# A change to a kernel

A Trainium2 kernel in raw Bass for eight cores. Each change is traced through the code before it is run; then its result is given, and at the end why.

## The inputs

From the reference program:

~~~python
kernel_name = 'mk_adj_seq_d1_adj_r2_938e06'
~~~

The reference program's inputs, by name, type and shape, before any split over the cores:

~~~text
x: float32 [4096, 128]
adj: int32 [4096, 4096]
L0_gnn_w_qkv: float32 [128, 384]
L0_gnn_w_proj: float32 [128, 128]
L0_gnn_b_proj: float32 [128]
L0_gnn_w1: float32 [128, 512]
L0_gnn_b1: float32 [512]
L0_gnn_w2: float32 [512, 128]
L0_gnn_b2: float32 [128]
L0_gnn_g1: float32 [128]
L0_gnn_be1: float32 [128]
L0_gnn_g2: float32 [128]
L0_gnn_be2: float32 [128]
~~~

## The kernel

This version passes the check below. Parts that the changes do not touch are left out, as marked.

~~~python
from contextlib import ExitStack
import numpy as np
import concourse.bass as bass
from concourse import mybir
ALU = mybir.AluOpType
ACT = mybir.ActivationFunctionType
AX = mybir.AxisListType
F32 = mybir.dt.float32
BF16 = mybir.dt.bfloat16
F16 = mybir.dt.float16
I32 = mybir.dt.int32
U32 = mybir.dt.uint32
CORES = 8
P = 128
BANK = 512
# ... lines 16 to 41 left out
H, A, B, C, E = range(5)
TILES = [Rows(10, 0, True), Rows(22, 11, True, 8), Rows(10, 26, False, 2), Rows(9, 37, True, 2), Rows(9, 40, False, 2)]
SLOTS = 50
LIGHT = [A, B, C, E]
# ... lines 46 to 48 left out
PIECES = {H: [(0, 11)], A: [(11, 18), (18, 26), (26, 34)], B: [(26, 34), (34, 37)], C: [(37, 40), (40, 47)],
          E: [(40, 47), (47, 50)]}
TABLE_TILES = 32
RAW = TABLE_TILES
HEAVY_TILES = 11
TABLE_GROUPS = 8
GROUPS = [list(range(4 * q, 4 * q + 4)) for q in range(TABLE_GROUPS)] + [[32, 33, 34], [35, 36, 37, 38], [39, 40, 41, 42]]
RAW_GATHERS = [(1, 3), (3, 7), (7, 11)]
BANKS_FILLED = [[i] for i in range(4)] + [g[u:u + 2] for g in GROUPS[1:TABLE_GROUPS] for u in (0, 2)] + [
# ... lines 58 to 66 left out
def graph_layer(nc, table, own_x, own_adj, heavy_adj, own_edges, w_qkv, w_proj, w1, w2, norm, b1_cols, biases, out):
    D = table.shape[1]
    N = FOLDS * POSITIONS
# ... lines 70 to 75 left out
    GROUP = BANK // P
    CHUNKS = N // BANK
    PAIRS = 2
    assert D == P and FF == BANK and own_adj.shape[0] == len(LIGHT) * P
# ... lines 80 to 86 left out
    with ExitStack() as ctx:
        def sb(name, shape, dt=F32):
            return ctx.enter_context(nc.sbuf_tensor(name, shape, dt))
        def psum(name, banks=1):
            return ctx.enter_context(nc.psum_tensor(name, [P, banks * BANK], F32))
# ... lines 92 to 116 left out
        position = sb("position", [1, 2 * BANK], F16)
        ones_half = sb("ones_half", [1, P], F16)
        ones_bf = sb("ones_bf", [1, P], BF16)
        fold_bit = sb("fold_bit", [P, FOLDS], I32)
        fold_gap = sb("fold_gap", [P, FOLDS], I32)
        part = sb("part", [P, 1], I32)
        part_fold = sb("part_fold", [P, 1], I32)
        part_half = sb("part_half", [P, 1], I32)
        first_row = sb("first_row", [P, 1], I32)
        part_first = sb("part_first", [P, 1], I32)
        part_turn = sb("part_turn", [P, 1], I32)
# ... lines 128 to 130 left out
        x_raw = sb("x_raw", [P, HEAVY_TILES, D])
        x_t = [sb(f"x_t{b}", [P, BANK]) for b in range(2)]
        kv = sb("kv", [P, SLOTS, 2 * D])
# ... lines 134 to 139 left out
        adj_sb = [sb(f"adj_sb{b}", [P, N], I32) for b in range(2)]
# ... lines 141 to 143 left out
        cand = sb("cand", [P, MAX_CANDS], I32)
        spread = sb("spread", [P, MAX_CANDS, FOLDS], I32)
        spread_rest = sb("spread_rest", [P, MAX_CANDS * FOLDS], I32)
        found = [sb(f"found{t}", [P, 8 * r.rounds]) for t, r in enumerate(TILES)]
        index = sb("index", [P, SLOTS], U32)
        found_either = sb("found_either", [P, SLOTS])
        far_if_none = sb("far_if_none", [P, SLOTS])
        far = sb("far", [P, 1])
        own_edges_sb = sb("own_edges_sb", [P, len(TILES)], I32)
        worst = sb("worst", [P, WORST])
        worst_of_row = sb("worst_of_row", [P, 1])
        too_many = sb("too_many", [P, 1])
        dense_needed = sb("dense_needed", [1, 1], I32)
        def parts(whole):
            used = [0]
            def part_of(*shape):
                size = int(np.prod(shape))
                taken = whole[:, used[0]:used[0] + size]
# ... lines 162 to 171 stand in the diff
                over_x(TILES[B].all, SUMMED), over_x(TILES[C].all, SUMMED), sb("prod_e", [P, TILES[E].all, SUMMED])[:]]
        s_raw = [sb(f"s_raw{t}", [P, r.all, HEADS]) for t, r in enumerate(TILES)]
        slot_bias = [sb(f"slot_bias{t}", [P, r.all]) for t, r in enumerate(TILES)]
        s_msk = [sb(f"s_msk{t}", [P, r.all, HEADS]) for t, r in enumerate(TILES)]
        s_max = sb("s_max", [P, len(TILES), HEADS])
        heavy_max = sb("heavy_max", [HEADS, HEAVY])
        heavy_max_wide = sb("heavy_max_wide", [HEADS, P])
        inv_sum = sb("inv_sum", [P, 2, HEADS])
        attn = sb("attn", [P, 2, D])
        attn_t = sb("attn_t", [P, 2, P])
        x2 = [sb(f"x2_{b}", [P, 2, D]) for b in range(2)]
        e_stat6 = sb("e_stat6", [P, 2, 6])
        e_mean_var = sb("e_mean_var", [P, 2, 2])
# ... lines 185 to 189 left out
        over_kv = parts(kv[:].rearrange("p s d -> p (s d)"))
        over_adj = parts(adj_sb[1][:].bitcast(F32))
        scores = over_kv(KEY_TILES, D)
        h_t = over_kv(N)
        q_t = over_kv(BANK)
        x_nrm = [over_kv(GROUP, D) for _ in range(2)]
        x_group = [over_kv(GROUP, D) for _ in range(2)]
# ... lines 197 to 218 left out
        ps_vb = ps_c[:, BANK:BANK + 1]
# ... lines 220 to 222 left out
        ps_f = [ps_kv[1][:, 0:2 * P], ps_kv[3][:, 0:2 * P], ps_c[:, 0:2 * P], ps_c[:, BANK:BANK + 2 * P]]
# ... lines 224 to 231 left out
        weights_in = sem("weights_in")
        heavy_adj_in = sem("heavy_adj_in")
        own_edges_in = sem("own_edges_in")
        heavy_x_in = sem("heavy_x_in")
        adj_in = [[sem(f"adj_in{s}_{half}") for half in range(2)] for s in range(len(LIGHT))]
        x_in = [sem(f"x_in{q}") for q in range(TABLE_GROUPS)]
        raw_in = [sem(f"raw_in{n}") for n in range(len(RAW_GATHERS))]
        kv_stored = [sem(f"kv_stored{q}") for q in range(TABLE_GROUPS)]
# ... lines 240 to 242 left out
        cols_made = sem("cols_made")
# ... lines 244 to 247 left out
        positions_made = sem("positions_made")
# ... lines 249 to 261 left out
        ring_clear = sem("ring_clear")
# ... lines 263 to 271 left out
        marked = [sem(f"marked{s}") for s in range(len(LIGHT))]
# ... lines 273 to 279 left out
        index_made = sem("index_made")
# ... lines 281 to 348 left out
        WEIGHT_LOADS = 5
        COLS = 6
# ... lines 351 to 357 left out
        ps_o = ps_c[:, 0:BANK]
        ps_unpacked = ps_c[:, BANK:BANK + P]
        warm_up = x_t[0][:].bitcast(BF16)[:, 0:BANK]
        def tokens(i):
            return x_sb[:, i, :] if i < TABLE_TILES else x_raw[:, i - RAW, :]
        def kept_keys_values(i):
            if i < 4:
                return kv[:, TILES[LIGHT[i]].own, :]
            if i < TABLE_TILES:
                return stage[:, (i // 4 - 1) % STAGES, i % 4, :]
            return kv[:, i - RAW, :]
        def kept_query(i):
            return queries[:, LIGHT[i] if i < 4 else H, :]
        def wait_tokens(engine, q):
            if q < TABLE_GROUPS:
                engine.wait_ge(x_in[q], 16)
            else:
                if q == TABLE_GROUPS:
                    engine.wait_ge(heavy_x_in, 16)
                first, last = RAW_GATHERS[q - TABLE_GROUPS]
                engine.wait_ge(raw_in[q - TABLE_GROUPS], 16 * (last - first))
        def halves(t):
            n = TILES[t].all
            return [(0, n // 2), (n // 2, n)]
        block = ctx.enter_context(nc.Block())
        @block.sync
        def _(sp):
            adj_tiles = own_adj.rearrange("(t p) n -> t p n", p=P)
            out_pairs = out.rearrange("(i b p) d -> i p b d", b=2, p=P)
            def rows_of_group(of, q, first_rows):
                at = first_rows[q // 2] + q % 2 * BANK
                rows = of[at:at + BANK, :]
                return rows.rearrange("(t p) d -> p t d", p=P) if q == 0 else rows.rearrange("(p t) d -> p t d", p=P)
# ... lines 391 to 396 stand in the diff
                sp.dma_start(adj_sb[s % 2][:, cols], adj_tiles[s][:, cols]).then_inc(adj_in[s][half], 16)
            def store_table(q):
                sp.wait_ge(kv_kept, banks_of(q)[-1] + 1)
                if q == 0:
                    for i in range(4):
                        sp.dma_start(rows_of_group(kv_dram, 0, [POSITIONS * k for k in range(FOLDS)])[:, i, :], kept_keys_values(i)).then_inc(kv_stored[0], 16)
                else:
                    sp.dma_start(rows_of_group(kv_dram, q, [POSITIONS * k for k in range(FOLDS)]), stage[:, (q - 1) % STAGES]).then_inc(kv_stored[q], 16)
            sp.dma_start(heavy_adj_sb, heavy_adj).then_inc(heavy_adj_in, 16)
            load_x(0)
            sp.dma_start(w_qkv_sb[:], w_qkv).then_inc(w_qkv_in, 16)
# ... lines 408 to 421 stand in the diff
            sp.dma_start(w1_sb[:], w1).then_inc(weights_in, 16)
            sp.dma_start(w2_sb[:], w2.rearrange("(b p) d -> p b d", p=P)).then_inc(weights_in, 16)
            sp.dma_start(b1_cols_sb[:], b1_cols).then_inc(weights_in, 16)
            sp.dma_start(bias_rows[:], biases).then_inc(weights_in, 16)
            def store(n, i):
                sp.wait_ge(e_y_made, n + 1)
                sp.dma_start(out_pairs[i], x2[n % 2][:]).then_inc(y_stored[n % 2], 16)
            def wait_stores(steps):
                for b in range(2):
                    sp.wait_ge(y_stored[b], 16 * (steps // 2))
            for i in range(PAIRS):
                store(i, i)
            wait_stores(PAIRS)
            sp.wait_ge(flag_made, 1)
            with sp.If(sp.value_load(dense_needed[0:1, 0:1], min_val=0, max_val=P) > 0):
                def load_x(g):
                    if g >= 2:
                        sp.wait_ge(f_normed, g - 1)
                    at = (POSITIONS << (g // 2)) + g % 2 * BANK
                    sp.dma_start(x_group[g % 2], table[at:at + BANK, :].rearrange("(t p) d -> p t d", p=P)
                                 ).then_inc(f_x_in[g % 2], 16)
                def load_tile(s):
                    if s >= 1:
                        sp.wait_ge(f_marked, s)
                    sp.dma_start(adj_sb[0][:], adj_tiles[s]).then_inc(f_adj_in, 16)
                for g in range(CHUNKS):
                    load_x(g)
                for s in range(len(LIGHT)):
# ... lines 450 to 454 left out
        def _(pool):
# ... lines 456 to 460 left out
            nc.gpsimd.iota(heavy_rest.bitcast(I32), [[1, BANK]], base=0, channel_multiplier=0).then_inc(part_made, 1)
            nc.gpsimd.memset(eps_col[:], EPS).then_inc(cols_made, 1)
            nc.gpsimd.memset(masked_col[:], MASKED).then_inc(cols_made, 1)
# ... lines 464 to 471 left out
            nc.gpsimd.affine_select(out=heavy_place[:, 1:HEAVY], in_=heavy_place[:, 1:HEAVY],
                                    compare_op=ALU.not_equal, fill=0.0, base=PARTS - FIRST_PARTS - PARTS,
                                    pattern=[[-PARTS, HEAVY - 1]], channel_multiplier=1).then_inc(places_made, 1)
            nc.gpsimd.memset(heavy_place[0:1, 0:1], 0.0).then_inc(places_made, 1)
            nc.gpsimd.iota(position_int, [[1, 2 * BANK]], base=0, channel_multiplier=0).then_inc(positions_counted, 1)
# ... lines 477 to 481 left out
            ins.then_inc(cols_made, 1)
# ... lines 483 to 495 left out
            nc.gpsimd.affine_select(out=off_diagonal[:], in_=off_diagonal[:], compare_op=ALU.not_equal, fill=0.0,
                                    base=0, pattern=[[-1, P]], channel_multiplier=1).then_inc(cols_made, 1)
            nc.gpsimd.memset(zero_col[:], 0.0).then_inc(cols_made, 1)
            nc.gpsimd.memset(ones_bf[:], 1.0).then_inc(cols_made, 1)
            def gather_tokens(j):
                n = next(n for n, (first, last) in enumerate(RAW_GATHERS) if first <= j < last)
                pool.indirect_dma_start(x_raw[:, j, :], None, table,
                                        bass.IndirectOffsetOnAxis(ap=index[:, j:j + 1], axis=0),
                                        bounds_check=TABLE_ROWS - 1, oob_is_err=False).then_inc(raw_in[n], 16)
            def gather(n):
                for j in range(*GATHERS[n]):
                    pool.indirect_dma_start(kv[:, j, :], None, kv_dram,
                                            bass.IndirectOffsetOnAxis(ap=index[:, j:j + 1], axis=0),
                                            bounds_check=N - 1, oob_is_err=False).then_inc(kv_in[n], 16)
            nc.gpsimd.memset(x_raw[:, 1:, :], 0.0).then_inc(raw_clear, 1)
            pool.wait_ge(raw_clear, 1)
            pool.wait_ge(index_made, 1)
            for j in range(*TILES[H].near):
                gather_tokens(j)
                if j == TILES[H].near[0]:
                    nc.gpsimd.memset(heavy_rows[:, HEAVY:], 0.0).then_inc(sums_made, 1)
                    nc.gpsimd.memset(heavy_rows[:, 0:HEAVY], 1.0).then_inc(const_step, 1)
                    nc.gpsimd.memset(ones_col[:], 1.0).then_inc(sums_made, 1)
                    nc.gpsimd.memset(ones_row[:], 1.0).then_inc(sums_made, 1)
                    nc.gpsimd.affine_select(out=light_ident[:], in_=ident[:], compare_op=ALU.is_ge, fill=0.0,
                                            base=-HEAVY, pattern=[[0, P]], channel_multiplier=1).then_inc(sums_made, 1)
                if j == TILES[H].near[0] + 1:
                    pool.wait_ge(const_step, 6)
                    nc.gpsimd.affine_select(out=heavy_rows[:, 0:HEAVY], in_=heavy_rows[:, 0:HEAVY],
                                            compare_op=ALU.is_ge, fill=0.0, base=PARTS - FIRST_PARTS,
                                            pattern=[[-PARTS, HEAVY]], channel_multiplier=1).then_inc(const_step, 1)
                    pool.wait_ge(const_step, 7)
                    nc.gpsimd.affine_select(out=heavy_rows[:, 0:HEAVY], in_=heavy_rows[:, 0:HEAVY],
                                            compare_op=ALU.is_ge, fill=0.0, base=FIRST_PARTS - 1,
# ... lines 530 to 538 stand in the diff
                pool.wait_ge(kv_stored[q], 64 if q == 0 else 16)
            gather(0)
            gather(1)
            pool.wait_ge(index_made, 4)
            gather(2)
            gather(3)
            pool.wait_ge(index_made, 5)
            gather(4)
            pool.wait_ge(index_made, 7)
            gather(5)
            gather(6)
            nc.gpsimd.memset(big_ident[:], 0.0).then_inc(const_step, 1)
            nc.gpsimd.memset(head_mask[:], 1.0).then_inc(const_step, 1)
# ... lines 552 to 566 left out
        def _(pe):
            pe.wait_ge(warm_up_made, 1)
            for _ in range(WARM_UPS):
                nc.tensor.matmul(ps_c[:, 0:BANK], warm_up[:, 0:P], warm_up, start=True, stop=True)
# ... lines 571 to 600 left out
            def codes(s):
                pe.wait_ge(marked[s], 2)
                pe.wait_ge(others_made, s + 1)
                if s >= 1:
                    pe.wait_ge(cands_found, sum(TILES[LIGHT[n]].chunks for n in range(s)))
                weights = light_fold_weights if s == 0 else fold_weights
                marks, at = nonzero[s % 2], s * P
                for bank in range(2):
                    cols = slice(bank * BANK, (bank + 1) * BANK)
                    nc.tensor.matmul(ps_c[:, cols], ones_half[:], position[:, cols], start=True, stop=False)
                    for k in range(1, FOLDS):
                        first = k * POSITIONS + bank * BANK
                        nc.tensor.matmul(ps_c[:, cols], weights[:, k, :], marks[:, first:first + BANK],
                                         start=False, stop=False)
                    if bank == 0:
                        if at > 0:
                            nc.tensor.matmul(ps_c[:, 0:at], weights[:, 0, :], marks[:, 0:at], start=False, stop=False)
                        if at + P < BANK:
                            nc.tensor.matmul(ps_c[:, at + P:BANK], weights[:, 0, :], marks[:, at + P:BANK],
                                             start=False, stop=False)
                        mm = nc.tensor.matmul(ps_c[:, at:at + P], weights[:, 0, :], others[s % 2][:],
                                              start=False, stop=True)
                    else:
                        mm = nc.tensor.matmul(ps_c[:, cols], weights[:, 0, :], marks[:, BANK:2 * BANK],
                                              start=False, stop=True)
                    mm.then_inc(codes_ready, 1)
            def share_heavy_max():
                pe.wait_ge(s_max_made, 1)
                nc.tensor.transpose(ps_max[0:HEADS, :], s_max[:, H, :], ident[:]).then_inc(heavy_max_turned, 1)
# ... lines 630 to 632 left out
            def sum_slots(t, weights, first=True, last=True, which=(0, 1)):
                pair, row = (0, 0) if t in (H, A) else (LIGHT.index(t) // 2, LIGHT.index(t) % 2)
                for half in which:
                    pe.wait_ge(weighted_made, 2 * t + half + 1)
                    for j in range(*halves(t)[half]):
# ... lines 638 to 651 left out
            def tail_project_start(n):
                if n == 1:
                    pe.wait_ge(attn_made, 1)
                if n >= PAIRS:
                    pe.wait_ge(e_x2_made, n)
                    pe.wait_ge(e_y_made, n)
                nc.tensor.matmul(ps_proj(n), ones_row[:], bias_rows[:, 0:D].unsqueeze(1).broadcast_to([1, 2, D]),
                                 start=True, stop=False)
                for b in range(2):
                    if n < PAIRS:
                        nc.tensor.matmul(ps_proj(n)[:, b * P:(b + 1) * P], value_bias[:].broadcast_to([P, P]),
                                         w_proj_sb[:], start=False, stop=False)
                    nc.tensor.matmul(ps_proj(n)[:, b * P:(b + 1) * P], ident[:], x_sb[:, 2 * (n % PAIRS) + b, :],
                                     start=False, stop=False)
# ... lines 666 to 676 left out
            def tail_out_bias(n):
                pe.wait_ge(e_x2_made, n + 1)
                nc.tensor.matmul(ps_out(n), ones_row[:], bias_rows[:, D:2 * D].unsqueeze(1).broadcast_to([1, 2, D]),
                                 start=True, stop=False)
# ... lines 681 to 690 left out
            def tail_out(n):
                for f in range(FB):
                    pe.wait_ge(e_gelu_made, FB * n + f + 1)
                    for b in range(2):
                        mm = nc.tensor.matmul(ps_out(n)[:, b * P:(b + 1) * P], gelu[:, f, b * P:(b + 1) * P],
                                              w2_sb[:, f, :], start=False, stop=(f == FB - 1 and b == 1))
                mm.then_inc(e_ff2_ready, 1)
            def dense_layout():
# ... lines 699 to 715 left out
                nc.tensor.matmul(ps_kv[2][:], w_qkv_sb[:, 0:D], h_t[:, 0:BANK], start=True, stop=True
# ... lines 717 to 725 left out
            def dense_scores(k):
                pe.wait_ge(d_q_fold_kept, k + 1)
                for c in range(CHUNKS):
                    if c >= BANKS:
                        pe.wait_ge(d_scores_kept, k * CHUNKS + c - BANKS + 1)
                    cols = slice(c * BANK, (c + 1) * BANK)
                    nc.tensor.matmul(ps_d[c % BANKS], pick[:].rearrange("p h r -> p (h r)"), nonzero[0][:, cols],
                                     start=True, stop=False)
                    nc.tensor.matmul(ps_d[c % BANKS], minus_big[:], ones_bf[:, 0:1].broadcast_to([1, BANK]),
# ... lines 735 to 752 left out
                mm.then_inc(d_out_ready, 1)
            def dense_unpack(k, i, first, last):
                pe.wait_ge(d_packed, k + 1)
                nc.tensor.matmul(ps_unpacked, place[:, PLACE - i * PACK:PLACE - i * PACK + P],
                                 packed.rearrange("p h d -> p (h d)"), start=first, stop=last
                                 ).then_inc(d_unpacked, 1)
            pe.wait_ge(ident_made, 2)
            turn(0)
            centre_weights()
            turn(1)
            pe.wait_ge(w_kept, 2)
            project(0)
            turn_value_bias()
# ... lines 766 to 772 stand in the diff
                    codes(0)
            turn(9)
            project(8)
# ... lines 776 to 808 stand in the diff
            with pe.If(pe.value_load(dense_needed[0:1, 0:1], min_val=0, max_val=P) > 0):
                pe.wait_ge(dense_consts_made, DENSE_CONSTS)
                dense_layout()
                for s in range(len(LIGHT)):
                    pe.wait_ge(f_marked, s + 1)
                    pe.wait_ge(f_place_made, 1)
                    for i in range(PACKS):
                        k = s * PACKS + i
                        if i == 0 and s >= 1:
                            pe.wait_ge(d_attn_made, s)
                            pe.wait_ge(e_gelu_made, FB * (PAIRS + s // 2))
                            pe.wait_ge(e_x2_made, PAIRS + s // 2)
                        dense_fold(k)
# ... lines 822 to 824 left out
                    if s % 2 == 1:
# ... lines 826 to 828 left out
                        tail_project_start(n)
                        tail_project(n)
                        tail_turn_norm(n)
                        tail_out_bias(n)
                        tail_feed(n, range(FB))
                        tail_out(n)
        @block.scalar
        def _(act):
# ... lines 837 to 847 left out
            def keep(q):
                act.wait_ge(rstd_made, q + 1)
                if STAGES < q < TABLE_GROUPS:
# ... lines 851 to 868 left out
            def mark(s, half):
                act.wait_ge(adj_in[s][half], 16)
                if s >= 2:
                    act.wait_ge(codes_ready, 2 * (s - 1))
                cols = slice(half * HALF, (half + 1) * HALF)
                nc.scalar.activation(nonzero[s % 2][:, cols], adj_sb[s % 2][:, cols].bitcast(U32), ACT.Sign
                                     ).then_inc(marked[s], 1)
            def slot_exp(t):
                act.wait_ge(s_sub_made, t + 1)
                nc.scalar.activation(prod[t][:, :, D:], s_msk[t][:], ACT.Exp, scale=SCALE).then_inc(p_made, 1)
# ... lines 879 to 885 left out
                nc.scalar.activation(e_log[:], e_mean_var[:, :, 1], ACT.Ln, bias=eps_col[:]).then_inc(e_log_made, 1)
                act.wait_ge(e_log_made, n + 1)
                nc.scalar.activation(e_rstd[:], e_log[:], ACT.Exp, scale=-0.5).then_inc(e_rstd_made, 1)
            def tail_h2(n):
                act.wait_ge(e_norm_turned, n + 1)
                if n >= 1:
                    act.wait_ge(e_ff1_ready, FB * n)
                nc.scalar.activation(h2_t[:], ps_norm, ACT.Identity, bias=norm_cols[:, 3:4],
                                     scale=norm_cols[:, 2:3]).then_inc(e_h2_made, 1)
            def tail_gelu(n):
                if n >= 1:
                    act.wait_ge(e_ff2_ready, n)
                for f in range(FB):
# ... lines 899 to 904 stand in the diff
            act.wait_ge(norm_in, 16)
            nc.scalar.activation(w_scaled[:], w_qkv_sb[:], ACT.Identity, scale=norm_cols[:, 0:1]
                                 ).then_inc(w_scaled_made, 1)
            keep_turned(0)
            keep_weights()
            keep_turned(1)
            act.wait_ge(cols_made, COLS)
            deviation(0)
            keep(0)
            deviation(1)
            for q in range(1, TABLE_GROUPS):
                if q + 1 < TABLE_GROUPS:
                    keep_turned(q + 1)
                    deviation(q + 1)
                if q == 3:
                    act.wait_ge(w_ready, 3)
                    nc.scalar.copy(value_bias[:], ps_vb).then_inc(value_bias_kept, 1)
                keep(q)
            keep_turned(8)
            deviation(8)
            keep_turned(9)
            keep(8)
            keep_turned(10)
            deviation(9)
# ... lines 929 to 952 stand in the diff
            tail_h2(1)
            tail_gelu(1)
            act.wait_ge(flag_made, 1)
            with act.If(act.value_load(dense_needed[0:1, 0:1], min_val=0, max_val=P) > 0):
                nc.scalar.preload_act_table_set(EXP_LN)
                for g in range(CHUNKS):
                    act.wait_ge(f_stats_made, g + 1)
                    if g >= 1:
                        act.wait_ge(f_normed, g)
                    nc.scalar.activation(log_var[:, 0:GROUP], mean_var[:, 0:GROUP, 1], ACT.Ln, bias=eps_col[:]
                                         ).then_inc(f_log_made, 1)
                    act.wait_ge(f_log_made, g + 1)
                    nc.scalar.activation(rstd[:, 0:GROUP], log_var[:, 0:GROUP], ACT.Exp, scale=-0.5
                                         ).then_inc(f_rstd_made, 1)
                    act.wait_ge(f_turned, g + 1)
                    nc.scalar.activation(h_t[:, g * BANK:(g + 1) * BANK], ps_t[0][:], ACT.Identity,
# ... lines 969 to 976 left out
                for s in range(len(LIGHT)):
# ... lines 978 to 997 left out
        def _(dve):
            nc.vector.memset(warm_up, 0.0).then_inc(warm_up_made, 1)
            def place_heavy_parts():
# ... lines 1001 to 1018 left out
                nc.vector.tensor_scalar(heavy_place, heavy_rest.bitcast(I32), heavy_step[:], heavy_base[:],
                                        ALU.mult, ALU.add).then_inc(places_made, 1)
            def mark(s, half):
                dve.wait_ge(adj_in[s][half], 16)
                cols = slice(half * HALF, (half + 1) * HALF)
                nc.vector.tensor_scalar(nonzero[s % 2][:, cols], adj_sb[s % 2][:, cols], 0.0, None, ALU.not_equal
                                        ).then_inc(marked[s], 1)
            def leave_out_own(s):
                dve.wait_ge(marked[s], 2)
                if s >= 2:
                    dve.wait_ge(codes_ready, 2 * (s - 1))
                nc.vector.tensor_tensor(others[s % 2][:], nonzero[s % 2][:, s * P:(s + 1) * P], off_diagonal[:], ALU.mult
                                        ).then_inc(others_made, 1)
# ... lines 1032 to 1044 left out
            def in_slots(t):
                slots = TILES[t].slots
                return found[t][:, 0:slots] if t in (H, A, C) else found[t][:, slots - 1::-1]
            def rows_at(slots, found_a, found_b=None, least=0.0):
# ... lines 1049 to 1060 left out
                nc.vector.tensor_tensor(index[:, cols], found_a, far_if_none[:, cols], ALU.max).then_inc(index_made, 1)
# ... lines 1062 to 1070 left out
            def search_heavy():
                dve.wait_ge(heavy_adj_in, 16)
                dve.wait_ge(places_made, 3)
                nc.vector.scalar_tensor_tensor(heavy_codes, heavy_adj_sb, 0.0, heavy_place, ALU.not_equal, ALU.mult
                                               ).then_inc(heavy_coded, 1)
                dve.wait_ge(heavy_coded, 1)
                find(H, heavy_codes, heavy_rest, 0.0)
                dve.wait_ge(round_found, rounds_before(H + 1))
                rows_at(TILES[H].near, in_slots(H), None, float(POSITIONS))
                note_bias(H, float(POSITIONS))
                nc.vector.tensor_scalar(worst[:, WORST_AT[H]:WORST_AT[H] + 1], found[H][:, TILES[H].slots:TILES[H].slots + 1],
                                        float(POSITIONS), None, ALU.subtract).then_inc(worst_noted, 1)
            def search(s):
                t = LIGHT[s]
                r = TILES[t]
                before = sum(TILES[n].chunks for n in LIGHT[:s])
                for c in range(r.chunks):
                    dve.wait_ge(codes_ready, 2 * s + (c + 1 if r.chunks == 2 else 2))
                    codes = ps_c[:, c * BANK:(c + 1) * BANK] if r.chunks == 2 else ps_c[:, c::r.chunks]
                    nc.vector.max(cand[:, 8 * c:8 * c + 8], codes).then_inc(cands_found, 1)
                dve.wait_ge(cands_found, before + r.chunks)
                nc.vector.tensor_tensor(spread[:, 0:r.cands, :],
                                        cand[:, 0:r.cands].unsqueeze(2).broadcast_to([P, r.cands, FOLDS]),
                                        fold_bit[:].unsqueeze(1).broadcast_to([P, r.cands, FOLDS]), ALU.bitwise_and
                                        ).then_inc(spread_made, 1)
                dve.wait_ge(spread_made, 2 * s + 1)
                nc.vector.tensor_tensor(spread[:, 0:r.cands, :], spread[:, 0:r.cands, :],
                                        fold_gap[:].unsqueeze(1).broadcast_to([P, r.cands, FOLDS]), ALU.subtract
                                        ).then_inc(spread_made, 1)
                dve.wait_ge(spread_made, 2 * s + 2)
                find(t, spread[:, 0:r.cands, :].rearrange("p a b -> p (a b)"), spread_rest[:, 0:r.cands * FOLDS], -BIG)
                dve.wait_ge(round_found, rounds_before(t + 1))
                if t == A:
                    n = SHARED_AB[0] - r.near[0]
                    rows_at((r.near[0], SHARED_AB[0]), in_slots(A)[:, 0:n])
                elif t == B:
                    n, m = SHARED_AB[0] - TILES[A].near[0], SHARED_AB[1] - SHARED_AB[0]
                    rows_at(SHARED_AB, in_slots(A)[:, n:], in_slots(B)[:, 0:m])
                    rows_at((SHARED_AB[1], r.near[1]), in_slots(B)[:, m:])
                elif t == C:
                    n = SHARED_CE[0] - r.near[0]
                    rows_at((r.near[0], SHARED_CE[0]), in_slots(C)[:, 0:n])
                else:
                    n, m = SHARED_CE[0] - TILES[C].near[0], SHARED_CE[1] - SHARED_CE[0]
                    rows_at(SHARED_CE, in_slots(C)[:, n:], in_slots(E)[:, 0:m])
                    rows_at((SHARED_CE[1], r.near[1]), in_slots(E)[:, m:])
                note_bias(t, 0.0)
                nc.vector.tensor_scalar(worst[:, WORST_AT[t]:WORST_AT[t] + r.chunks], cand[:, 7:r.cands:8],
                                        float(POSITIONS), None, ALU.subtract).then_inc(worst_noted, 1)
                note_found(t)
                if t == B:
                    nc.vector.tensor_tensor(worst[:, WORST_AB:WORST_AB + m], in_slots(A)[:, n:], in_slots(B)[:, 0:m],
                                            ALU.min).then_inc(worst_noted, 1)
                if t == E:
                    nc.vector.tensor_tensor(worst[:, WORST_CE:WORST_CE + m], in_slots(C)[:, n:], in_slots(E)[:, 0:m],
                                            ALU.min).then_inc(worst_noted, 1)
            def statistics(q):
                tiles = GROUPS[q]
                wait_tokens(dve, q)
                for i in tiles:
                    ins = nc.vector.bn_stats(stat6[:, i, :], tokens(i))
                ins.then_inc(stat6_made, 1)
                dve.wait_ge(stat6_made, q + 1)
                for i in tiles:
                    ins = nc.vector.bn_aggr(mean_var[:, i, :], stat6[:, i, :])
                ins.then_inc(stats_made, 1)
            def note_own_edges():
                dve.wait_ge(own_edges_in, 16)
                for t, r in enumerate(TILES):
                    at = r.own - r.first
                    ins = nc.vector.tensor_scalar(slot_bias[t][:, at:at + 1], own_edges_sb[:, t:t + 1], 0.0, MASKED,
                                                  ALU.is_equal, ALU.mult)
                ins.then_inc(own_bias_made, 1)
            def add_query_bias(tiles, bank):
                dve.wait_ge(kv_kept, bank + 1)
                dve.wait_ge(w_kept, 2)
                n = len(tiles)
                nc.vector.tensor_tensor(queries[:, tiles[0]:tiles[-1] + 1, :], queries[:, tiles[0]:tiles[-1] + 1, :],
                                        query_bias[:].unsqueeze(1).broadcast_to([P, n, D]), ALU.add
                                        ).then_inc(queries_made, 1)
            products_made = [0]
            def products(t, n):
                r, (first, last) = TILES[t], PIECES[t][n]
                if t == H:
                    dve.wait_ge(kv_kept, len(BANKS_FILLED))
                    dve.wait_ge(queries_made, 2)
                else:
                    for g, (a, b) in enumerate(GATHERS):
                        if a < last and first < b:
                            dve.wait_ge(kv_in[g], 16 * (b - a))
                into = prod[t][:, r.inside((first, last)), 0:D]
                nc.vector.tensor_tensor(into, kv[:, first:last, 0:D],
                                        queries[:, t, :].unsqueeze(1).broadcast_to([P, last - first, D]), ALU.mult
                                        ).then_inc(prod_made, 1)
                products_made[0] += 1
                dve.wait_ge(prod_made, products_made[0])
                nc.vector.tensor_reduce(s_raw[t][:, r.inside((first, last)), :],
                                        into.rearrange("p s (h d) -> p s h d", d=HD), AX.X, ALU.add
                                        ).then_inc(s_raw_made, 1)
# ... lines 1170 to 1179 left out
            def subtract_max(t):
# ... lines 1181 to 1183 left out
                if t == H:
# ... lines 1185 to 1200 left out
            def weigh_values(t):
                r = TILES[t]
                dve.wait_ge(p_made, t + 1)
                for first, last in halves(t):
                    nc.vector.tensor_tensor(
                        prod[t][:, first:last, 0:D].rearrange("p s (h d) -> p s h d", d=HD),
                        kv[:, r.first + first:r.first + last, D:].rearrange("p s (h d) -> p s h d", d=HD),
                        prod[t][:, first:last, D:].unsqueeze(3).broadcast_to([P, last - first, HEADS, HD]),
                        ALU.mult).then_inc(weighted_made, 1)
# ... lines 1210 to 1233 left out
            def tail_norm(n):
                dve.wait_ge(e_rstd_made, n + 1)
                dve.wait_ge(e_x2_made, n + 1)
                if n >= 1:
                    dve.wait_ge(e_norm_turned, n)
                for b in range(2):
                    ins = nc.vector.tensor_scalar(x2_norm[:, b, :], x2[n % 2][:, b, :],
                                                  e_mean_var[:, b, 0:1], e_rstd[:, b:b + 1], ALU.subtract, ALU.mult)
                ins.then_inc(e_norm_made, 1)
            def tail_end(n):
                dve.wait_ge(e_ff2_ready, n + 1)
                nc.vector.tensor_tensor(x2[n % 2][:], ps_out(n).rearrange("p (b d) -> p b d", b=2), x2[n % 2][:], ALU.add
                                        ).then_inc(e_y_made, 1)
            def reduce_flags():
                dve.wait_ge(worst_noted, 1 + 2 * len(LIGHT) + 2)
                nc.vector.tensor_reduce(worst_of_row[:], worst[:], AX.X, ALU.max).then_inc(worst_reduced, 1)
                dve.wait_ge(worst_reduced, 1)
                nc.vector.tensor_scalar(too_many[:], worst_of_row[:], 0.0, None, ALU.is_ge
                                        ).then_inc(flag_summed, 1)
# ... lines 1253 to 1276 left out
            def dense_mark(s):
# ... lines 1278 to 1280 left out
                nc.vector.tensor_scalar(nonzero[0][:], adj_sb[0][:], 0.0, None, ALU.not_equal).then_inc(f_marked, 1)
# ... lines 1282 to 1302 left out
            def dense_pack(k):
                dve.wait_ge(d_probs_made, k + 1)
                nc.vector.reciprocal(inv_sum_d[:], row_sum[:]).then_inc(d_inv_sum, 1)
                dve.wait_ge(d_inv_sum, k + 1)
                dve.wait_ge(d_out_ready, k + 1)
                if k >= 1:
                    dve.wait_ge(d_unpacked, k)
                nc.vector.scalar_tensor_tensor(packed, ps_o[:, 0:D].rearrange("p (h d) -> p h d", d=HD),
                                               inv_sum_d[:], pack_mask[:].unsqueeze(2).broadcast_to([P, HEADS, HD]),
                                               ALU.mult, ALU.mult).then_inc(d_packed, 1)
            def dense_finish(s):
                dve.wait_ge(d_unpacked, PACKS * (s + 1))
                dve.wait_ge(e_attn_turned, PAIRS + s // 2)
# ... lines 1316 to 1373 stand in the diff
            weigh_values(E)
            tail_end(0)
            finish_attention(1)
            tail_statistics(1)
            tail_norm(1)
            tail_end(1)
            dve.wait_ge(flag_made, 1)
            with dve.If(dve.value_load(dense_needed[0:1, 0:1], min_val=0, max_val=P) > 0):
                dense_layout()
                dve.wait_ge(dense_consts_made, DENSE_CONSTS)
                dve.wait_ge(f_q_kept, 1)
                for s in range(len(LIGHT)):
                    dense_mark(s)
                    for i in range(PACKS):
                        k = s * PACKS + i
                        dense_pack_queries(k, s, i)
                        dense_scores(k)
                        dense_pack(k)
                    dense_finish(s)
                    if s % 2 == 1:
                        n = PAIRS + s // 2
                        tail_statistics(n)
                        tail_norm(n)
                        tail_end(n)
NAMES = ["table", "own_x", "own_adj", "heavy_adj", "own_edges", "w_qkv", "w_proj", "w1", "w2", "norm", "b1_cols",
# ... lines 1399 to 1405 left out
def kernel(**inputs):
# ... lines 1407 to 1416 left out
    def layout(core):
# ... lines 1418 to 1423 left out
        heavy_adj = np.zeros((P, BANK), adj.dtype)
        own_edges = np.zeros((P, len(TILES)), adj.dtype)
        for p in range(P):
# ... lines 1427 to 1430 left out
            if p == 0 or (p >= FIRST_PARTS and p % PARTS == 0):
                own_edges[p, H] = adj[heavy_rows[p], heavy_rows[p]]
        for s, t in enumerate(LIGHT):
            own_edges[:, t] = adj[own[s * P:(s + 1) * P], own[s * P:(s + 1) * P]]
        return dict(same, table=table, own_x=x[heavy_rows][None], own_adj=np.ascontiguousarray(adj[np.ix_(own, tokens)]),
# ... lines 1436 to 1447 left out
~~~

## The check

Each version is built for the chip and then run in the instruction-level simulator with its race detector on. The run must end, and the outputs must be finite and agree with the reference within bounds. A version can fail by a data race, a semaphore race, a deadlock, NaN or inf, wrong values, a read of memory that it has not written, or a refusal by the build. The simulator fills memory that was never written with NaN and refuses most reads of bytes that still belong to an earlier tile.

## Change 1, to the kernel above

~~~diff
--- before.py
+++ after.py
@@ -162,10 +162,10 @@
                 used[0] += size
                 return taken if len(shape) == 1 else taken.rearrange("p (a b) -> p a b", b=shape[1])
             return part_of
-        before_gathers = parts(kv[:, 12:26, :].rearrange("p s d -> p (s d)"))
-        heavy_place, heavy_codes, heavy_rest = (before_gathers(BANK) for _ in range(3))
-        heavy_adj_sb = before_gathers(BANK).bitcast(I32)
-        position_int = before_gathers(2 * BANK)[0:1].bitcast(I32)
+        under_adj = parts(adj_sb[1][:].bitcast(F32))
+        heavy_place, heavy_codes, heavy_rest = (under_adj(BANK) for _ in range(3))
+        heavy_adj_sb = under_adj(BANK).bitcast(I32)
+        position_int = under_adj(2 * BANK)[0:1].bitcast(I32)
         over_stage = parts(stage[:].rearrange("p b t d -> p (b t d)"))
         over_x = parts(x_sb[:, 4:, :].rearrange("p t d -> p (t d)"))
         prod = [sb("prod_h", [P, TILES[H].all, SUMMED])[:], over_stage(TILES[A].all, SUMMED),
@@ -391,6 +391,9 @@
             def load_x(q):
                 sp.dma_start(x_sb[:, 4 * q:4 * q + 4, :], rows_of_group(table, q, [POSITIONS << k for k in range(FOLDS)])).then_inc(x_in[q], 16)
             def load_adjacency(s, half):
+                if s == 1 and half == 0:
+                    sp.wait_ge(index_made, 1)
+                    sp.wait_ge(positions_made, 1)
                 if s >= 2:
                     sp.wait_ge(marked[s - 2], 2 if s == 2 else half + 1)
                 cols = slice(half * HALF, (half + 1) * HALF)
@@ -408,14 +411,17 @@
             sp.dma_start(norm_cols[:], norm).then_inc(norm_in, 16)
             for q in range(1, TABLE_GROUPS):
                 load_x(q)
+            load_adjacency(0, 0)
+            load_adjacency(0, 1)
+            sp.dma_start(x_raw[:, 0, :], own_x[0]).then_inc(heavy_x_in, 16)
             sp.dma_start(own_edges_sb[:], own_edges).then_inc(own_edges_in, 16)
-            sp.dma_start(x_raw[:, 0, :], own_x[0]).then_inc(heavy_x_in, 16)
-            load_adjacency(0, 0)
-            store_table(0)
-            load_adjacency(0, 1)
-            for q in range(1, TABLE_GROUPS):
+            for q in range(TABLE_GROUPS):
                 store_table(q)
-            for s in range(1, len(LIGHT)):
+                if q == 3:
+                    load_adjacency(1, 0)
+                if q == 5:
+                    load_adjacency(1, 1)
+            for s in range(2, len(LIGHT)):
                 for half in range(2):
                     load_adjacency(s, half)
             sp.dma_start(w_proj_sb[:], w_proj).then_inc(weights_in, 16)
@@ -530,9 +536,7 @@
                                             pattern=[[PARTS, HEAVY]], channel_multiplier=-1).then_inc(const_step, 1)
                     pool.wait_ge(const_step, 8)
                     nc.gpsimd.memset(heavy_rows[0:FIRST_PARTS, 0:1], 1.0).then_inc(sums_made, 1)
-            pool.wait_ge(positions_made, 1)
-            for a, b in ((12, 24), (24, 36), (38, 49)):
-                nc.gpsimd.memset(kv[:, a:b, :], 0.0).then_inc(ring_clear, 1)
+            nc.gpsimd.memset(kv[:, 24:36, :], 0.0).then_inc(ring_clear, 1)
             pool.wait_ge(ring_clear, 3)
             pool.wait_ge(index_made, 2)
             for q in range(TABLE_GROUPS):
@@ -766,7 +770,7 @@
             for q in range(1, TABLE_GROUPS):
                 turn(q + 1 if q + 1 < TABLE_GROUPS else TABLE_GROUPS)
                 project(q)
-                if q == 5:
+                if q == 6:
                     pe.wait_ge(positions_made, 1)
                     pe.wait_ge(fold_weights_made, 3)
                     pe.wait_ge(value_bias_kept, 1)
@@ -776,33 +780,32 @@
             turn(10)
             project(9)
             project(10)
+            codes(1)
             pe.wait_ge(sums_made, 5)
             pe.wait_ge(kv_kept, len(BANKS_FILLED))
+            codes(2)
             share_heavy_max()
-            pe.wait_ge(cols_made, COLS)
-            codes(1)
+            codes(3)
             sum_slots(H, heavy_rows, last=False)
-            codes(2)
-            codes(3)
             pe.wait_ge(flag_summed, 1)
             nc.tensor.matmul(ps_flag, too_many[:], ones_col[:], start=True, stop=True).then_inc(flag_summed, 1)
+            pe.wait_ge(weights_in, 16 * WEIGHT_LOADS)
+            tail_project_start(0)
             sum_slots(A, light_ident, first=False)
             sum_slots(B, ident)
-            pe.wait_ge(weights_in, 16 * WEIGHT_LOADS)
-            tail_project_start(0)
             tail_turn(0)
             tail_project(0)
+            tail_project_start(1)
+            tail_out_bias(0)
             tail_turn_norm(0)
-            tail_out_bias(0)
             tail_feed(0, range(FB))
-            tail_out(0)
             sum_slots(C, ident)
-            tail_project_start(1)
             sum_slots(E, ident)
             tail_turn(1)
             tail_project(1)
+            tail_out(0)
+            tail_out_bias(1)
             tail_turn_norm(1)
-            tail_out_bias(1)
             tail_feed(1, range(FB))
             tail_out(1)
             pe.wait_ge(flag_made, 1)
@@ -899,6 +902,7 @@
                     act.wait_ge(e_ff1_ready, FB * n + f + 1)
                     nc.scalar.activation(gelu[:, f, :], ps_f[f], ACT.Gelu_apprx_tanh, bias=b1_cols_sb[:, f:f + 1]
                                          ).then_inc(e_gelu_made, 1)
+            nc.scalar.memzero(kv[:, 38:49, :]).then_inc(ring_clear, 1)
             act.wait_ge(positions_counted, 1)
             nc.scalar.copy(position[:], position_int).then_inc(positions_made, 1)
             act.wait_ge(w_qkv_in, 16)
@@ -929,24 +933,22 @@
             keep(9)
             deviation(10)
             keep(10)
-            mark(1, 0)
-            mark(1, 1)
-            slot_exp(H)
             mark(2, 0)
             mark(2, 1)
             mark(3, 0)
             mark(3, 1)
+            slot_exp(H)
             act.wait_ge(weights_in, 16 * WEIGHT_LOADS)
             slot_exp(A)
             slot_exp(B)
             tail_turned(0)
             tail_deviation(0)
+            slot_exp(C)
+            slot_exp(E)
             nc.scalar.preload_act_table_set(GELU)
             tail_h2(0)
             tail_gelu(0)
             nc.scalar.preload_act_table_set(EXP_LN)
-            slot_exp(C)
-            slot_exp(E)
             tail_turned(1)
             tail_deviation(1)
             nc.scalar.preload_act_table_set(GELU)
@@ -1316,58 +1318,62 @@
                 nc.vector.tensor_copy(attn[:, s % 2, :], ps_unpacked).then_inc(d_attn_made, 1)
             place_heavy_parts()
             search_heavy()
-            for q in range(4):
+            for q in range(3):
                 statistics(q)
-            note_own_edges()
-            add_query_bias(LIGHT, 3)
-            for q in range(4, 7):
+            nc.vector.memset(kv[:, 12:24, :], 0.0).then_inc(ring_clear, 1)
+            for q in range(3, 6):
                 statistics(q)
             mark(0, 0)
-            statistics(7)
+            statistics(6)
             mark(0, 1)
             dve.wait_ge(cols_made, COLS)
             leave_out_own(0)
+            statistics(7)
             statistics(8)
             search(0)
+            mark(1, 0)
+            mark(1, 1)
+            leave_out_own(1)
             statistics(9)
             statistics(10)
+            note_own_edges()
+            add_query_bias(LIGHT, 3)
+            search(1)
             add_query_bias([H], banks_of(8)[0])
             products(H, 0)
+            leave_out_own(2)
             slot_scores(H)
+            search(2)
             share_heavy_max()
             subtract_max(H)
-            weigh_values(H)
+            leave_out_own(3)
             for q in range(TABLE_GROUPS):
                 dve.wait_ge(kv_stored[q], 64 if q == 0 else 16)
             products(A, 0)
-            leave_out_own(1)
-            search(1)
+            search(3)
+            weigh_values(H)
+            reduce_flags()
             products(A, 1)
-            leave_out_own(2)
-            search(2)
             products(A, 2)
-            products(B, 0)
-            leave_out_own(3)
-            search(3)
-            products(B, 1)
             slot_scores(A)
             subtract_max(A)
+            products(B, 0)
+            products(B, 1)
             slot_scores(B)
             subtract_max(B)
             weigh_values(A)
             weigh_values(B)
-            reduce_flags()
-            products(C, 0)
             dve.wait_ge(flag_summed, 2)
             nc.vector.tensor_copy(dense_needed[:], ps_flag).then_inc(flag_made, 1)
+            products(C, 0)
+            products(C, 1)
             finish_attention(0)
+            products(E, 0)
             tail_statistics(0)
-            tail_norm(0)
-            products(C, 1)
-            products(E, 0)
+            products(E, 1)
             slot_scores(C)
             subtract_max(C)
-            products(E, 1)
+            tail_norm(0)
             slot_scores(E)
             subtract_max(E)
             weigh_values(C)
~~~

### Trace

1. The hunks, in order.
 - Scratch: `heavy_place`, `heavy_codes`, `heavy_rest`, `heavy_adj_sb` and `position_int` move from `kv[:, 12:26, :]` to `adj_sb[1]`.
 - SP: `load_adjacency(1, 0)` gains waits on `index_made` 1 and `positions_made` 1. The loads for s=1 go between table stores, and the own x and own edges loads are reordered.
 - Pool: only `kv[:, 24:36, :]` is cleared there, and a `positions_made` wait goes. ACT gains `memzero(kv[:, 38:49, :])` and DVE gains `memset(kv[:, 12:24, :])`.
 - PE: `codes(0)` moves to q == 6. `codes(1..3)`, `tail_project_start`, `tail_out_bias` and `tail_out(0)` move.
 - ACT: `mark(1, ·)` leaves, `slot_exp(H)` comes after the marks of 3, and `slot_exp(C)`/`slot_exp(E)` come before `tail_h2(0)`.
 - DVE: `mark(1, ·)` arrives, and searches, products, `weigh_values(H)`, `reduce_flags` and the tail steps move. The hunk ends at `weigh_values(C)`.

2. Does the scratch fit, and is it free before the adjacency lands? `parts` hands out 3·512 + 512 + 1024 = 3072 words. With 32 table tiles of 128 tokens, a row of `adj_sb[1]` has 4096. `load_adjacency(1, 0)` waits for `index_made` 1, which `rows_at` raises after `round_found` covers all of H's rounds, so the heavy scratch has been read by then. `positions_made` 1 follows the ACT copy out of `position_int`. The second half is issued later on the same SP queue, behind those waits. Closed.

3. Clearing of `kv`. The three clears cover 12..23, 24..35 and 38..48, the ranges Pool cleared before. Each increments `ring_clear` once, and `pool.wait_ge(ring_clear, 3)` needs all three. The removed `positions_made` wait protected scratch in `kv` that no longer lies there. The own slots 11, 36, 37 and 49 stay outside the clears. How `nc.scalar.memzero` is lowered on ACT the Trainium skill does not say; nothing rests on it below.

4. Marks of s=1 on DVE. `mark(1, 0)` waits `adj_in[1][0]` ≥ 16 and writes `nonzero[1]`. `load_adjacency(3, half)` waits `marked[1]` ≥ half + 1, and both increments come from DVE in order; the Trainium skill's PSUM page gives VectorE a strict FIFO queue. ACT's `mark(3, ·)` overwrites `nonzero[1]` only after `codes_ready` 4, hence after `codes(1)`, which itself waited for `others_made` 2. That closes the read by `leave_out_own(1)` too.

5. Can the search phase stall? PE reaches `codes(0)` after `project(6)`. DVE has made `marked[0]` 2 and `others_made` 1 without waiting for codes, and `statistics(7)` follows, so ACT's `deviation(7)` is fed. `search(0)` takes `codes_ready` 1 and 2. `codes(1)` needs `marked[1]` 2 and `others_made` 2, both placed on DVE before `search(1)`. `codes(2)` needs `marked[2]` from ACT, which asks `codes_ready` 2, and `others_made` 3. `share_heavy_max` on PE comes after `codes(2)`, while on DVE it comes after `search(2)`. `codes(3)` needs `others_made` 4, from `leave_out_own(3)` after `subtract_max(H)`. These orders agree.

6. Pool gathers: `index_made` values 2, 4, 5 and 7 come from `search(0)`, `search(1)`, `search(2)` and `search(3)`. `products(A, 0)` sits after `search(2)`, so it waits only for gathers whose index is already made. `reduce_flags` asks `worst_noted` 1 + 8 + 2 = 11 and follows `search(3)`. No stall arises here.

7. Middle of PE: `sum_slots(H)` waits `weighted_made` 1 and 2, given by `weigh_values(H)` after `search(3)`. ACT's `slot_exp(H)` comes after `mark(3, 1)`, which needs SP's load of s=3 and `codes_ready` 4; both are available. The flag matmul waits `flag_summed` 1, from `reduce_flags` just after `weigh_values(H)`. The banks of `ps_proj`, `ps_out` and `ps_flag` are defined in lines left out, so whether the earlier `tail_project_start` clobbers a bank is not decided here.

8. First tail. DVE runs `finish_attention(0)`, `tail_statistics(0)`, `tail_norm(0)`, then `subtract_max(E)`. ACT runs `slot_exp(C)` and `slot_exp(E)` before `tail_h2(0)`. PE stands in `tail_feed(0, ...)` until `h2_t` is made. ACT needs `s_sub_made` 5, and DVE reaches `subtract_max(E)` without needing the feed. This part proceeds: `gelu` of step 0 can be made, and PE goes on to `sum_slots(C)` and `sum_slots(E)` once DVE has run `weigh_values(C)` and `weigh_values(E)`.

9. Does the moved `tail_out(0)` agree with DVE? The new PE order is `sum_slots(E, ident)`, `tail_turn(1)`, `tail_project(1)`, `tail_out(0)`. The DVE lines after the hunk are unchanged: `weigh_values(E)`, `tail_end(0)`, `finish_attention(1)`. `tail_end(0)` begins with `dve.wait_ge(e_ff2_ready, n + 1)`, here 1. The only printed increment of that semaphore is `mm.then_inc(e_ff2_ready, 1)` at the end of `tail_out`, and the first call is `tail_out(0)`. So DVE stands at `tail_end(0)` until PE passes `tail_turn(1)` and `tail_project(1)`.

10. What does `tail_turn(1)` need? It turns pair 1's attention, produced by `finish_attention(1)`. Its body is left out, but `attn_made` 1 likely stands for pair 0's result, so turning pair 1 properly needs `attn_made` 2. DVE gives that only in `finish_attention(1)`, behind `tail_end(0)`. The cycle is: PE at `tail_turn(1)` waits for `finish_attention(1)`; DVE at `tail_end(0)` waits for `tail_out(0)`; PE issues that only after `tail_turn(1)`. In the earlier order `tail_out(0)` stood before `sum_slots(C, ident)`, so no cycle existed.

11. Could another engine break it? ACT's next steps are `tail_turned(1)` and `tail_deviation(1)`, which follow PE's turn and the tail of pair 1; ACT neither makes attention nor raises `e_ff2_ready`. SP's `store(0, 0)` waits `e_y_made` 1 from `tail_end(0)`. Pool has no part. The wait values are met on no schedule.

12. Weighing: scratch, clears, marks and search order close. Bank reuse by the earlier projection start is undecided from the printed lines. The cycle between `tail_turn(1)` before `tail_out(0)` on PE and `tail_end(0)` before `finish_attention(1)` on DVE is certain on every schedule, given that turning pair 1 waits for its attention. The forecast is a deadlock.

Verdict before the run: it deadlocks (chance of passing: 4 in 100).

### Result

The version deadlocked.

~~~text
DeadlockException: Deadlock detected!
simulate(): machine quiescent with 7 timeline(s) still parked — deadlock:
  Core 0: PE waits for DVE, DVE waits for PE.
  The program has branches, so an instruction said to be still to come may never run.
  Core 0: PE is stuck at I-715 (EventSemaphore, just before kernel.py:654): attn_made (Sem197) is 1 and must be >= 2. DVE I-5976 (TensorTensor, kernel.py:1218) would add 1, but comes 3 instructions after I-5971, where DVE is stuck.
  Core 0: DVE is stuck at I-5971 (TensorTensor, kernel.py:1247): e_ff2_ready (Sem211) is 0 and must be >= 1. PE I-732 (Matmult, kernel.py:699) would add 1, but comes 12 instructions after I-715, where PE is stuck; 3 more instructions would add to it.
  Core 0: SP is stuck at I-104 (DMACopy, kernel.py:434): e_y_made (Sem212) is 0 and must be >= 1. DVE I-5971 (TensorTensor, kernel.py:1247) would add 1, but DVE is stuck at it; 3 more instructions would add to it.
  Core 0: PL is stuck at I-7180 (EventSemaphore, just after kernel.py:568): barrier_Pool_Activation_PE_DVE_SP_gather (Sem96) is 0 and must be >= 4. ACT I-7171 (Drain, just after kernel.py:998) would add 1, but comes 405 instructions after I-4757, where ACT is stuck; 3 more instructions would add to it.
  Core 0: ACT is stuck at I-4757 (EventSemaphore, just before kernel.py:886): e_attn_turned (Sem198) is 1 and must be >= 2. PE I-717 (Matmult, kernel.py:654) would add 1, but comes 2 instructions after I-715, where PE is stuck; 2 more instructions would add to it.
~~~

## Trying a fix

Steps 9 and 10 found this fault. PE stops with `attn_made` 1 instead of 2, DVE in `tail_end(0)` with `e_ff2_ready` 0 instead of 1. The repair must issue `tail_out(0)` before `tail_turn(1)`; moving it on PE leaves DVE's order intact.

~~~diff
--- before.py
+++ after.py
@@ -802,7 +802,7 @@
             sum_slots(C, ident)
             sum_slots(E, ident)
+            tail_out(0)
             tail_turn(1)
             tail_project(1)
-            tail_out(0)
             tail_out_bias(1)
             tail_turn_norm(1)
~~~

ACT makes step 0's gelu before it waits in `tail_turned(1)`, so `tail_out(0)` can run, release `tail_end(0)` and let `finish_attention(1)` raise `attn_made` to 2. The output step still follows `sum_slots(E, ident)`. The remaining risk is a PSUM bank shared with the earlier projection or bias starts, whose definitions are left out, or a race the deadlock hid. With `tail_end(0)` again ahead of `tail_turn(1)`, that risk looks modest. Chance of passing: 84 in 100.

The patched version passed the check.

The run confirms that the new PE order breaks the cycle, though it was not run on a chip. The patch cures the fault and keeps `tail_out(0)` behind `sum_slots(E, ident)`; it gives up placing it after pair 1's turn and projection. "The repair must issue `tail_out(0)` before `tail_turn(1)`" is too strong: placing `tail_end(0)` after `finish_attention(1)` on DVE would also break this cycle.

## Why change 1 failed

The deciding rule is in the code: each engine meets its waits in its own program order, and here the two orders form a cycle on every schedule. Before the change `tail_out(0)` stood ahead of `sum_slots(C, ident)`, so it waited neither for `tail_turn(1)` nor for `finish_attention(1)`. A chip would hang too (not run); the Trainium skill's page on debugging hangs names an unsatisfiable set of semaphore waits as a usual cause.

The trace in hindsight. The forecast was right, and steps 9 and 10 decided it. The body of `tail_turn` is left out, so its wait was inferred; the deadlock message confirms it. Recounted: 3·512 + 512 + 1024 = 3072 words; `worst_noted` 1 + 8 + 2 = 11; `s_sub_made` 5 for `slot_exp(E)`. Step 5 is loose where `search(0)` takes `codes_ready` 1 and 2: it waits for 1 only if A has two chunks, and otherwise waits for 2 each time. `Rows` is left out, and the result is the same either way.

Step 7 left open whether the earlier `tail_project_start` clobbers a bank, and step 3 how `memzero` is lowered on ACT. The patched version keeps both lines, so the check accepts them; that settles nothing about the chip.

To carry over. When a producing block such as `tail_out(0)` moves past another wait on its engine, list what that wait needs, and check that none of it stands behind the block's consumer, either on the consumer's own engine or through waits on other engines. Here `finish_attention(1)` stands behind `tail_end(0)` on DVE.
